# A change to a kernel

A Trainium2 kernel in raw Bass for eight cores. Each change is traced through the code before it is run; then its result is given, and at the end why.

## The inputs

From the reference program:

~~~python
kernel_name = 'mk_vit_tower_d2_tok_img1024_r4_b74220'
~~~

The reference program's inputs, by name, type and shape, before any split over the cores:

~~~text
x: float32 [16, 3, 96, 96]
L0_tok_W1: float32 [768, 256]
L0_tok_b1: float32 [256]
L0_tok_W2: float32 [256, 256]
L0_tok_b2: float32 [256]
L0_attn_qkv_w: float32 [256, 768]
L0_attn_qkv_b: float32 [768]
L0_attn_out_w: float32 [256, 256]
L0_attn_out_b: float32 [256]
L0_attn_w1: float32 [256, 1024]
L0_attn_b1: float32 [1024]
L0_attn_w2: float32 [1024, 256]
L0_attn_b2: float32 [256]
L0_attn_g1: float32 [256]
L0_attn_be1: float32 [256]
L0_attn_g2: float32 [256]
L0_attn_be2: float32 [256]
L0_ffn_shared_up: float32 [2, 128, 256]
L0_ffn_shared_down: float32 [2, 256, 128]
L0_ffn_routed_up: float32 [16, 128, 256]
L0_ffn_routed_down: float32 [16, 256, 128]
L0_ffn_router_w: float32 [16, 256]
L1_attn_Wq: float32 [256, 256]
L1_attn_bq: float32 [256]
L1_attn_Wk: float32 [256, 256]
L1_attn_bk: float32 [256]
L1_attn_Wv: float32 [256, 256]
L1_attn_bv: float32 [256]
L1_attn_Wo: float32 [256, 256]
L1_attn_bo: float32 [256]
L1_ffn_in_proj_w: float32 [4, 768, 256]
L1_ffn_in_proj_b: float32 [4, 768]
L1_ffn_out_proj_w: float32 [4, 256, 256]
L1_ffn_out_proj_b: float32 [4, 256]
L1_ffn_ln1_w: float32 [4, 256]
L1_ffn_ln1_b: float32 [4, 256]
L1_ffn_lin1_w: float32 [4, 1024, 256]
L1_ffn_lin1_b: float32 [4, 1024]
L1_ffn_lin2_w: float32 [4, 256, 1024]
L1_ffn_lin2_b: float32 [4, 256]
L1_ffn_ln2_w: float32 [4, 256]
L1_ffn_ln2_b: float32 [4, 256]
L1_ffn_gate_w: float32 [4, 256]
L1_ffn_gate_b: float32 [4]
~~~

## The kernel

This version passes the check below. Parts that the changes do not touch are left out, as marked.

~~~python
from contextlib import ExitStack
import numpy as np
import concourse.bass as bass
from concourse import mybir
F32 = mybir.dt.float32
ALU = mybir.AluOpType
ACT = mybir.ActivationFunctionType
AX = mybir.AxisListType
P = 128
CORES = 8
IMAGES = 16
IMG = IMAGES // CORES
TOK = 36
T = IMG * TOK
D = 256
C = D // P
HEADS = 16
HD = D // HEADS
PATCH = 768
KP = PATCH // P
FF = 1024
FB = FF // P
W1_PARTS = 3
KW = KP // W1_PARTS
BANK = 512
SHARED, ROUTED, TOPK = 2, 16, 4
MOE = SHARED + ROUTED
EXPERTS, TOP2 = 4, 2
LN_EPS = 1e-5
ATTN_EPS = 1e-6
ROW = 64
PADDED = TOK + ROW
HC = P // HD
HB = HC // 2
STACKS = [3, 3, 3, 3, 2, 2]
STACK = max(STACKS)
STACK_AT = [sum(STACKS[:g]) for g in range(len(STACKS))]
PER_BANK = BANK // P
UP_GROUPS = [(e, min(PER_BANK, MOE - e)) for e in range(0, MOE, PER_BANK)]
WARM = {"load": 4, "norm0": 1, "norm1": 4, "norm2": 6, "heads": 8, "rest": 5, "pieces": 1, "rows": 2, "back": 2,
        "norm4": 8}
def softmax_order():
    return [c * HC + b * HB + s for b in range(2) for c in range(C) for s in range(HB)]
def bias_columns():
    names = [("tok_b1", C), ("g1", C), ("be1", C), ("g2", C), ("be2", C)]
    for e in range(EXPERTS):
        names += [(f"e{e}_bq", C), (f"e{e}_bk", C), (f"e{e}_bv", C), (f"e{e}_b1", FB),
                  (f"e{e}_g1", C), (f"e{e}_be1", C)]
    at, out = 0, {}
    for name, n in names:
        out[name] = (at, n)
        at += n
    return out, at
ROWS = {"tok_b2": D, "l0_qkv_b": 3 * D, "l0_out_b": D, "l0_b1": FF, "l0_b2": D, "l1_qkv_b": 3 * D, "l1_out_b": D,
        "gate_b": EXPERTS}
def row_places():
    at, out = 0, {}
    for name, n in ROWS.items():
        out[name] = slice(at, at + n)
        at += n
    return out, at
# ... lines 62 to 70 left out
    at, source, place = 0, {}, {}
# ... lines 72 to 74 left out
    last = f"e{EXPERTS - 1}_qkv"
# ... lines 76 to 80 left out
HALF = HEADS // 2
FIRST = P // 2
REST = T - FIRST
QUERIES = HALF + 1
PARTS = 2
KEY_SHARE, VALUE_SHARE = 3, 2
PART = HALF // PARTS
MIXED = PART * TOK * HD // D
PIECES = D // HD
MIX_ROWS = IMG * 2 * MIXED
assert PART * TOK * HD == MIXED * D
assert REST * HEADS == P
K_IDENT = 0
K_BLOCK = K_IDENT + P
K_HALF = K_BLOCK + P + HC
K_STACK = K_HALF + HB
K_IMAGE = K_STACK + D
K_FIRST = K_IMAGE + IMG
K_ROLE = K_FIRST + ROUTED
K_SHAPE = K_ROLE + HEADS
# ... lines 101 to 113 left out
def build_tower(nc, patches, weights, biases, rows, residuals, router, gate, be2, constants, out):
# ... lines 115 to 117 left out
    with ExitStack() as ctx:
        def sb(name, shape):
            return ctx.enter_context(nc.sbuf_tensor(name, shape, F32))
        def sem(name):
            return ctx.enter_context(nc.semaphore(name))
        a_bank = [ctx.enter_context(nc.psum_tensor(f"a_bank{i}", [P, BANK], F32)) for i in range(3)]
        s_bank = ctx.enter_context(nc.psum_tensor("s_bank", [P, 2, BANK], F32))
        a_bank += [s_bank[:, 0], s_bank[:, 1]]
        f_bank = [ctx.enter_context(nc.psum_tensor(f"f_bank{i}", [P, BANK], F32)) for i in range(3)]
        w = sb("w", [P, held])
        kc = sb("kc", [P, K_SHAPE])
        bias = sb("bias", [P, nbias])
# ... lines 130 to 142 left out
        minus_half = sb("minus_half", [T, 1])
        rstd = sb("rstd", [T, 2])
        xt = sb("xt", [P, C, T])
        ut = sb("ut", [T, FF])
        hid = sb("hid", [P, FB, T])
        qk = sb("qk", [T, 2 * D])
        den = sb("den", [PADDED, HEADS])
# ... lines 150 to 212 left out
        qt = sb("qt", [P, C, PADDED])
        mx = sb("mx", [PADDED, HEADS])
        on = sb("on", [PADDED, D])
        ot = sb("ot", [P, C, T])
        x1 = sb("x1", [P, C, T])
# ... lines 218 to 224 left out
        norm_centred, norm_ready, norm_ready_act = sem("norm_centred"), sem("norm_ready"), sem("norm_ready_act")
        norm_t_full, norm_t_ready = sem("norm_t_full"), sem("norm_t_ready")
        sum_full = sem("sum_full")
        up_full, up_copied, up_t_full, hid_ready = sem("up_full"), sem("up_copied"), sem("up_t_full"), sem("hid_ready")
        var_ready, rstd_ready = sem("var_ready"), sem("rstd_ready")
        residual_ready = sem("residual_ready")
        half_set, dve_step = sem("half_set"), sem("dve_step")
# ... lines 232 to 251 left out
            sem(n) for n in ("means_ready", "logits_full", "gate_in", "gate_exp", "gate_ready"))
        gate_t_full, gate_t_ready, base_full, base_ready = (
            sem(n) for n in ("gate_t_full", "gate_t_ready", "base_full", "base_ready"))
        first_k_full, first_k_copied = sem("first_k_full"), sem("first_k_copied")
        eqk_full, eqk_copied, ev_full, ev_ready = (sem(n) for n in ("eqk_full", "eqk_copied", "ev_full", "ev_ready"))
        ev_copied, ev_dma = sem("ev_copied"), sem("ev_dma")
        eqk_t_full, q_ready, k_ready = sem("eqk_t_full"), sem("q_ready"), sem("k_ready")
        scores_full, scores_in, exp_ready, p_t_full, p_t_ready = (
            sem(n) for n in ("scores_full", "scores_in", "exp_ready", "p_t_full", "p_t_ready"))
        o_full, o_ready, o_t_full, o_t_ready = (sem(n) for n in ("o_full", "o_ready", "o_t_full", "o_t_ready"))
        attn_full, z1_ready, z1_t_full, x1_ready, x1_b_ready = (
            sem(n) for n in ("attn_full", "z1_ready", "z1_t_full", "x1_ready", "x1_b_ready"))
        eup_full, eup_copied, eup_t_full, relu_act, relu_dve = (
            sem(n) for n in ("eup_full", "eup_copied", "eup_t_full", "relu_act", "relu_dve"))
        gain2_gated, ffn_full, ffn_taken, ffn_centred, acc_ready, out_dma = (
            sem(n) for n in ("gain2_gated", "ffn_full", "ffn_taken", "ffn_centred", "acc_ready", "out_dma"))
        block = ctx.enter_context(nc.Block())
        def weight(name, k, n, cols):
            at = place[name].start + k * n
            return w[:, at + cols.start:at + cols.stop]
        def bc(name, c):
            at = bcol[name][0] + c
            return bias[:, at:at + 1]
        def ident(r, n):
            return kc[r.start:r.stop, K_IDENT + r.start:K_IDENT + r.start + n]
        def qk_banks(e):
            return (f_bank[1], f_bank[0], f_bank[2]) if e == 1 else (a_bank[0], a_bank[1], a_bank[3])
        def up_banks(e):
            if e + 1 < EXPERTS:
                return f_bank[0:2], (f_bank[2], f_bank[0])
            return (a_bank[0], a_bank[2]), (f_bank[2], a_bank[1])
        rows_of = [slice(ROW * i, ROW * i + TOK) for i in range(IMG)]
        toks_of = [slice(TOK * i, TOK * (i + 1)) for i in range(IMG)]
        tokens = slice(0, T)
# ... lines 286 to 288 left out
            def more(self, s, by=1):
                self.n[s.name] = self.n.get(s.name, 0) + by
                self.eng.wait_ge(s, self.n[s.name])
# ... lines 292 to 385 left out
        def _(pe):
            t = Tally(pe)
            def wait_weight(name):
                pe.wait_ge(w_dma[name], 16)
            def project(o, lhs, name, n, cols, kn=C, start=True, stop=True):
                for k in range(kn):
                    last = nc.tensor.matmul(o, lhs[:, k], weight(name, k, n, cols),
                                            start=start and k == 0, stop=stop and k == kn - 1)
                return last
            def transpose_tokens(o, src, n=C):
                for c in range(n):
                    last = nc.tensor.transpose(o[:, T * c:T * (c + 1)], src[:, P * c:P * (c + 1)], ident(tokens, T))
                return last
            def stay_warm(o, wait):
                for _ in range(WARM[wait]):
                    nc.tensor.matmul(o[:, 0:P], zeros[:], zeros[:], start=True, stop=True)
            def add_bias(o, name, cols=slice(None)):
                return nc.tensor.matmul(o, first_row[:, 0:o.shape[0]], row[:, rowat[name]][:, cols], start=True, stop=False)
            def add_residual(o, src, start=False):
                t.more(residual_ready)
                nc.tensor.matmul(o, ident(tokens, T), src, start=start, stop=False)
            def norm_transposed():
                for c in range(C):
                    t.more([norm_ready, norm_ready_act][c])
                    nc.tensor.transpose([a_bank[1], a_bank[3]][c][:, 0:T], z[:, P * c:P * (c + 1)], ident(tokens, T)
                                        ).then_inc(norm_t_full, 1)
# ... lines 412 to 458 left out
                    last = nc.tensor.matmul(f_bank[0][ROW * i:ROW * i + n, (P + HC) * c:(P + HC) * (c + 1)],
                                            xt[:, c, TOK * i:TOK * i + n], kv[:, c, i], start=True, stop=True)
            last.then_inc(y_full, 1)
            add_bias(up_bank[0][0:T, :], "l0_b1", slice(0, BANK))
            pe.wait_ge(y_ready, 1)
            for c in range(C):
                last = nc.tensor.transpose(a_bank[1][:, PADDED * c:PADDED * (c + 1)], y[:, P * c:P * (c + 1)],
                                           ident(slice(0, PADDED), PADDED))
            last.then_inc(y_t_full, 1)
            wait_weight("l0_out")
            pe.wait_ge(y_t_ready, IMG)
            project(total, xt, "l0_out", D, slice(0, D), start=False).then_inc(sum_full, 1)
            add_bias(up_bank[1][0:T, :], "l0_b1", slice(BANK, FF))
            stay_warm(f_bank[2], "norm1")
            norm_transposed()
            pe.wait_ge(residual_ready, 2)
            add_bias(total, "l0_b2")
            wait_weight("l0_up")
            t.more(norm_t_ready, C)
            def ffn_up(b, k):
                last = nc.tensor.matmul(up_bank[b][0:T, :], xt[:, k], weight("l0_up", k, FF, slice(BANK * b, BANK * (b + 1))),
                                        start=False, stop=k == C - 1)
                if k == C - 1:
                    last.then_inc(up_full, 1)
            def ffn_transpose(b):
                pe.wait_ge(up_copied, b + 1)
                transpose_tokens([f_bank[2], f_bank[0]][b], ut[:, BANK * b:], FB // 2).then_inc(up_t_full, 1)
            def ffn_down(first, stop):
                for k in range(first, stop):
                    pe.wait_ge(hid_ready, k // (FB // 2) + 1)
                    last = nc.tensor.matmul(total, hid[:, k], weight("l0_down", k, D, slice(0, D)),
                                            start=False, stop=k == FB - 1)
                return last
            for k in range(C):
                ffn_up(0, k)
            ffn_up(1, 0)
            ffn_transpose(0)
            ffn_up(1, 1)
            add_residual(total, h[:])
            wait_weight("l0_down")
            ffn_down(0, 2)
            ffn_transpose(1)
            ffn_down(2, FB).then_inc(sum_full, 1)
            stay_warm(f_bank[0], "norm2")
            norm_transposed()
            add_residual(total, h[:], start=True)
# ... lines 505 to 594 left out
            pe.wait_ge(mix_ready, PARTS)
            project(total, xt, "l1_out", D, slice(0, D), start=False).then_inc(sum_full, 1)
            stay_warm(f_bank[0], "norm4")
            norm_transposed()
            t.more(norm_t_ready, C)
            def project_qk(e):
                wait_weight(f"e{e}_qkv")
                project(qk_banks(e)[0][0:T, :], xt, f"e{e}_qkv", 3 * D, slice(0, 2 * D)).then_inc(eqk_full, 1)
            def project_first_v(i):
                pe.wait_ge(stacked, 1)
                for k in range(C):
                    last = nc.tensor.matmul(a_bank[2][0:STACK * TOK, D * i:D * (i + 1)],
                                            xt3[:, IMG * k + i].rearrange("p s t -> p (s t)"),
                                            weight("e0_qkv", k, 3 * D, slice(2 * D, 3 * D)),
                                            start=k == 0, stop=k == C - 1)
                if i == IMG - 1:
                    last.then_inc(ev_full, 1)
            def project_v(e):
                project(a_bank[2][0:T, 0:D], xt, f"e{e}_qkv", 3 * D, slice(2 * D, 3 * D)).then_inc(ev_full, 1)
            def transpose_qk(e):
                pe.wait_ge(eqk_copied, e + 1)
                _, q_t, k_t = qk_banks(e)
                transpose_tokens(k_t, qk[:, D:]).then_inc(eqk_t_full, 1)
                transpose_tokens(q_t, qk).then_inc(eqk_t_full, 1)
            def scores(e):
                if e == 0:
                    pe.wait_ge(pads_zero, 2)
                else:
                    pe.wait_ge(attn_taken, e)
                pe.wait_ge(k_ready, C * (e + 1))
                for c in range(C):
                    pe.wait_ge(q_ready, C * e + c + 1)
                    for i in range(IMG):
                        for b in range(2):
                            r = slice(P // 2 * b, P // 2 * (b + 1))
                            last = nc.tensor.matmul(s_bank[ROW * i:ROW * (i + 1), b, HB * TOK * c:HB * TOK * (c + 1)],
                                                    qt[r, c, TOK * i:TOK * i + ROW], kx[r, c, :, toks_of[i]],
                                                    start=True, stop=True)
                            if c == C - 1 and i == IMG - 1:
                                last.then_inc(scores_full, 1)
            def transpose_probs(e):
                pe.wait_ge(exp_ready, e + 1)
                for g, n in enumerate(STACKS):
                    o = a_bank[g // 4][0:n * TOK, PADDED * (g % 4):PADDED * (g % 4 + 1)]
                    last = nc.tensor.transpose(o, ex[:, STACK_AT[g]:STACK_AT[g] + n].rearrange("p n k -> p (n k)"),
                                               ident(slice(0, PADDED), PADDED))
                    if g in (3, len(STACKS) - 1):
                        last.then_inc(p_t_full, 1)
            def probs_values(e):
                pe.wait_ge(ev_ready, e + 1)
                if e == 1:
                    pe.wait_ge(base_ready, 1)
                for g, n in enumerate(STACKS):
                    if g in (0, 4):
                        pe.wait_ge(p_t_ready, 2 * e + g // 4 + 1)
                    f = slice(HD * STACK_AT[g], HD * (STACK_AT[g] + n))
                    for i in range(IMG):
                        last = nc.tensor.matmul(a_bank[2][rows_of[i], f], pt[0:n * TOK, g, rows_of[i]],
                                                v_stack[0:n * TOK, i, f], start=True, stop=True)
                last.then_inc(o_full, 1)
            def transpose_out(e):
                pe.wait_ge(o_ready, IMG * (e + 1))
                for c in range(C):
                    last = nc.tensor.transpose(a_bank[3][:, PADDED * c:PADDED * (c + 1)], on[:, P * c:P * (c + 1)],
                                               ident(slice(0, PADDED), PADDED))
                last.then_inc(o_t_full, 1)
            def project_out(e):
                wait_weight(f"e{e}_out")
                o, last = a_bank[4][0:T, 0:D], e == EXPERTS - 1
                if last:
                    nc.tensor.matmul(o, ident(tokens, T), x_ob[:, e], start=True, stop=False)
                for k in range(C):
                    pe.wait_ge(o_t_ready, C * e + k + 1)
                    product = nc.tensor.matmul(o, ot[:, k], weight(f"e{e}_out", k, D, slice(0, D)),
                                               start=k == 0 and not last, stop=k == C - 1)
                product.then_inc(attn_full, 1)
            def transpose_z1(e):
                pe.wait_ge(z1_ready, e + 1)
                transpose_tokens(f_bank[2], z).then_inc(z1_t_full, 1)
            def up(e, b, first=0, stop=C):
                wait_weight(f"e{e}_up")
                if b and 0 < e < EXPERTS - 1:
                    pe.wait_ge(ffn_taken, e)
                for k in range(first, stop):
                    pe.wait_ge(x1_ready, C * e + k + 1)
                    product = nc.tensor.matmul(up_banks(e)[0][b][0:T, :], x1[:, k],
                                               weight(f"e{e}_up", k, FF, slice(BANK * b, BANK * (b + 1))),
                                               start=k == 0, stop=k == C - 1)
                if stop == C:
                    product.then_inc(eup_full, 1)
            def transpose_up(e, b):
                pe.wait_ge(eup_copied, 2 * e + b + 1)
                transpose_tokens(up_banks(e)[1][b], ut[:, BANK * b:], FB // 2).then_inc(eup_t_full, 1)
            def down(e, first, stop):
                wait_weight(f"e{e}_down")
                o, last = f_bank[1][0:T, 0:D], e == EXPERTS - 1
                for k in range(first, stop):
                    pe.wait_ge([relu_dve, relu_act][k // (FB // 2)], FB // 2 * e + k % (FB // 2) + 1)
                    product = nc.tensor.matmul(o, hid[:, k], weight(f"e{e}_down", k, D, slice(0, D)),
                                               start=k == 0 and not last, stop=k == FB - 1)
                if stop == FB:
                    product.then_inc(ffn_full, 1)
            def finish_attention(n, e):
                if n + 1 < EXPERTS:
                    down(e, 0, 3)
                    transpose_out(n)
                    if n + 2 < EXPERTS:
                        project_qk(n + 2)
                    else:
                        project_v(n + 1)
                    project_out(n)
                    if n + 2 < EXPERTS:
                        project_v(n + 1)
                    transpose_qk(n + 1)
                    down(e, 3, FB)
                    transpose_z1(n)
                    scores(n + 1)
                else:
                    down(e, 0, 2)
                    transpose_out(n)
                    project_out(n)
                    down(e, 2, FB - 1)
                    transpose_z1(n)
                    down(e, FB - 1, FB)
            wait_weight("e0_qkv")
            project(f_bank[2][0:T, 0:D], xt, "e0_qkv", 3 * D, slice(D, 2 * D)).then_inc(first_k_full, 1)
            project(qk_banks(0)[0][0:T, 0:D], xt, "e0_qkv", 3 * D, slice(0, D)).then_inc(eqk_full, 1)
            pe.wait_ge(first_k_copied, 1)
            transpose_tokens(qk_banks(0)[2], qk[:, D:]).then_inc(eqk_t_full, 1)
            add_bias(f_bank[0][0:T, 0:EXPERTS], "gate_b")
            pe.wait_ge(means_ready, 1)
            for c in range(C):
                last = nc.tensor.matmul(f_bank[0][0:T, 0:EXPERTS], xm_t[:, c].rearrange("p i t -> p (i t)"), gt[:, c],
                                        start=False, stop=c == C - 1)
            last.then_inc(logits_full, 1)
            pe.wait_ge(eqk_copied, 1)
            transpose_tokens(qk_banks(0)[1], qk).then_inc(eqk_t_full, 1)
            project_first_v(0)
            scores(0)
            project_first_v(1)
            project_qk(1)
            transpose_probs(0)
            probs_values(0)
            pe.wait_ge(gate_in, 1)
            transpose_qk(1)
            transpose_out(0)
            project_v(1)
            project_out(0)
            project_qk(2)
            scores(1)
            transpose_z1(0)
            pe.wait_ge(ev_copied, 1)
# ... lines 747 to 749 left out
            for e in range(EXPERTS):
                n = e + 1
                up(e, 0)
                if e == 0:
                    pe.wait_ge(eqk_copied, 3)
                    pe.wait_ge(gate_ready, 1)
                    nc.tensor.transpose(a_bank[0][0:EXPERTS, 0:T], gw[:], ident(tokens, T)).then_inc(gate_t_full, 1)
                if n < EXPERTS:
                    up(e, 1)
                    if e == 0:
                        pe.wait_ge(gate_t_ready, 1)
                        nc.tensor.matmul(base, gw_t[:], be2_rows[:], start=False, stop=True).then_inc(base_full, 1)
                    transpose_probs(n)
                    transpose_up(e, 0)
                    transpose_up(e, 1)
                    probs_values(n)
                    finish_attention(n, e)
                else:
                    up(e, 1, 0, 1)
                    transpose_up(e, 0)
                    up(e, 1, 1, C)
                    pe.wait_ge(x1_b_ready, e + 1)
                    nc.tensor.matmul(f_bank[1][0:T, 0:D], ident(tokens, T), x1_b, start=True, stop=False)
                    down(e, 0, 1)
                    transpose_up(e, 1)
                    down(e, 1, FB)
        @block.scalar
        def _(act_e):
            t = Tally(act_e)
# ... lines 779 to 785 left out
            def features(o, c):
                return o[:, T * c:T * (c + 1)]
# ... lines 788 to 791 left out
            def norm_taken(g=None, b=None):
                scale_chunk()
                t.more(norm_t_full)
                if g:
                    a.activation(xt[:, 0], features(a_bank[1], 0), ACT.Identity, scale=bc(g, 0), bias=bc(b, 0)
                                 ).then_inc(norm_t_ready, 1)
                else:
                    a.activation(xt[:, 0], features(a_bank[1], 0), ACT.Copy).then_inc(norm_t_ready, 1)
                t.more(norm_t_full)
# ... lines 801 to 818 left out
            nc.scalar.preload_act_table_set("gelu_and_others")
            for b in range(2):
                act_e.wait_ge(up_full, b + 1)
                a.activation(ut[:, BANK * b:BANK * (b + 1)], [f_bank[1], a_bank[0]][b][0:T, :], ACT.Copy
                             ).then_inc(up_copied, 1)
                act_e.wait_ge(up_t_full, b + 1)
                f = slice(FB // 2 * b, FB // 2 * (b + 1))
                a.activation(hid[:, f].rearrange("p f t -> p (f t)"), [f_bank[2], f_bank[0]][b][:, 0:FB // 2 * T], ACT.Gelu
                             ).then_inc(hid_ready, 1)
            norm_taken()
            nc.scalar.preload_act_table_set("exp_and_others")
            act_e.wait_ge(router_in, 1)
            a.activation(probs[:], a_bank[3][0:T, 0:ROUTED], ACT.Exp, bias=lim[:, 0:1]).then_inc(router_exp, 1)
            moe_bank = [f_bank[0], f_bank[1], f_bank[2], a_bank[4], a_bank[0]]
            for g, (e, n) in enumerate(UP_GROUPS):
# ... lines 834 to 882 left out
            rows_taken(1)
            norm_taken()
            def queries(e):
                act_e.wait_ge(eqk_t_full, 2 * e + 2)
                if e == 0:
                    act_e.wait_ge(pads_zero, 2)
                for c in range(C):
                    a.activation(qt[:, c, 0:T], features(qk_banks(e)[1], c), ACT.Identity, bias=bc(f"e{e}_bq", c)
                                 ).then_inc(q_ready, 1)
            def exponentials(e):
                act_e.wait_ge(scores_in, e + 1)
                a.activation(ex[:], ex[:], ACT.Exp, scale=HD ** -0.5).then_inc(exp_ready, 1)
# ... lines 895 to 902 left out
            def outputs_t(e):
                act_e.wait_ge(o_t_full, e + 1)
                for c in range(C):
                    o_t = a_bank[3][:, PADDED * c:PADDED * c + ROW * IMG].rearrange("p (i r) -> p i r", r=ROW)[:, :, 0:TOK]
                    a.activation(ot[:, c].rearrange("p (i t) -> p i t", t=TOK), o_t, ACT.Identity,
                                 bias=bc(f"e{e}_bv", c)).then_inc(o_t_ready, 1)
            def affine1(e):
                act_e.wait_ge(z1_t_full, e + 1)
                for c in range(C):
                    a.activation(x1[:, c], features(f_bank[2], c), ACT.Identity, scale=bc(f"e{e}_g1", c),
                                 bias=bc(f"e{e}_be1", c)).then_inc(x1_ready, 1)
            def copy_qk(e):
                act_e.wait_ge(eqk_full, e + 1)
                act_e.wait_ge(eqk_t_full, 2 * e)
                a.activation(qk[:], qk_banks(e)[0][0:T, :], ACT.Copy).then_inc(eqk_copied, 1)
            def copy_v(e):
                act_e.wait_ge(ev_full, e + 1)
                if e > 1:
                    act_e.wait_ge(ev_dma, 16 * IMG * STACK * (e - 1))
                a.activation(v_tok, a_bank[2][0:T, 0:D], ACT.Copy).then_inc(ev_copied, 1)
            def up_copy(e, b):
                act_e.wait_ge(eup_full, 2 * e + b + 1)
                a.activation(ut[:, BANK * b:BANK * (b + 1)], up_banks(e)[0][b][0:T, :], ACT.Copy
                             ).then_inc(eup_copied, 1)
            def relus(e):
                act_e.wait_ge(eup_t_full, 2 * e + 2)
                for j in range(FB // 2):
                    a.activation(hid[:, FB // 2 + j], features(up_banks(e)[1][1], j), ACT.Relu, bias=bc(f"e{e}_b1", FB // 2 + j)
                                 ).then_inc(relu_act, 1)
            def finish_attention(n):
                outputs_t(n)
                if n + 1 < EXPERTS:
                    copy_v(n + 1)
                    queries(n + 1)
                if n + 2 < EXPERTS:
                    copy_qk(n + 2)
                affine1(n)
            act_e.wait_ge(eqk_full, 1)
            a.activation(qk[:, 0:D], qk_banks(0)[0][0:T, 0:D], ACT.Copy).then_inc(eqk_copied, 1)
            queries(0)
            exponentials(0)
            probs_t(0)
            copy_qk(1)
            act_e.wait_ge(gate_in, 1)
            a.activation(gw[:], gw[:], ACT.Exp).then_inc(gate_exp, 1)
            act_e.wait_ge(scores_full, 2)
            queries(1)
            outputs_t(0)
            copy_v(1)
            affine1(0)
            copy_qk(2)
            for e in range(EXPERTS):
                n = e + 1
                if n < EXPERTS:
                    exponentials(n)
                up_copy(e, 0)
                if e == 0:
                    act_e.wait_ge(gate_t_full, 1)
                    a.activation(gw_t[:], a_bank[0][0:EXPERTS, 0:T], ACT.Copy).then_inc(gate_t_ready, 1)
                up_copy(e, 1)
                if e == 0:
                    act_e.wait_ge(base_full, 1)
                    a.activation(acc[:], a_bank[2][0:T, 0:D], ACT.Copy).then_inc(base_ready, 1)
                if n < EXPERTS:
                    probs_t(n)
# ... lines 968 to 971 left out
        def _(dve):
# ... lines 973 to 991 left out
            def norm_taken(g=None, b=None):
                t.more(norm_t_full, C)
                if g:
                    v.tensor_scalar(xt[:, 1], a_bank[3][:, 0:T], bc(g, 1), bc(b, 1), ALU.mult, ALU.add
                                    ).then_inc(norm_t_ready, 1)
                else:
                    v.tensor_copy(xt[:, 1], a_bank[3][:, 0:T]).then_inc(norm_t_ready, 1)
# ... lines 999 to 1141 left out
            def values(e):
# ... lines 1143 to 1150 left out
                v.tensor_tensor(v_stack[:], copies,
                                kc[0:m, K_STACK:K_IMAGE].unsqueeze(1).to_broadcast([m, IMG, D]), ALU.mult
                                ).then_inc(ev_ready, 1)
            def keys(e):
                dve.wait_ge(eqk_t_full, 2 * e + 1)
                for c in range(C):
                    kt = qk_banks(e)[2][:, T * c:T * (c + 1)]
                    v.scalar_tensor_tensor(kx[:, c], kt.unsqueeze(1).to_broadcast([P, HB, T]), bc(f"e{e}_bk", c),
                                           kc[:, K_HALF:K_STACK].unsqueeze(2).to_broadcast([P, HB, T]),
                                           ALU.add, ALU.mult).then_inc(k_ready, 1)
            def shift_scores(e):
                dve.wait_ge(scores_full, 2 * (e + 1))
# ... lines 1163 to 1176 left out
                                    a_bank[2][r, 0:D].rearrange("p (n d) -> p n d", d=HD),
                                    mx[r].unsqueeze(2).to_broadcast([TOK, HEADS, HD]), ALU.mult).then_inc(o_ready, 1)
            def relus(e):
                dve.wait_ge(eup_t_full, 2 * e + 1)
                for j in range(FB // 2):
                    v.tensor_scalar(hid[:, j], up_banks(e)[1][0][:, T * j:T * (j + 1)], bc(f"e{e}_b1", j),
                                    0.0, ALU.add, ALU.max).then_inc(relu_dve, 1)
            def norms(n, e=None):
                if n < EXPERTS:
# ... lines 1186 to 1217 left out
                v.scalar_tensor_tensor(acc[:], xe[:], rstd[:, 1:2], acc[:], ALU.mult, ALU.add).then_inc(acc_ready, 1)
            dve.wait_ge(pads_zero, 2)
            v.memset(lg[:], -3e38)
            dve.wait_ge(first_k_full, 1)
            v.tensor_copy(qk[:, D:], f_bank[2][0:T, 0:D]).then_inc(first_k_copied, 1)
            keys(0)
            shift_scores(0)
            values(0)
# ... lines 1226 to 1255 left out
def head_columns(order):
    return np.concatenate([np.arange(HD * n, HD * (n + 1)) for n in order])
def kernel(**inputs):
# ... lines 1259 to 1272 left out
    w["l1_qkv"] = np.concatenate([a[f"L1_attn_W{n}"].T for n in "qkv"], axis=1)
    w["l1_out"] = a["L1_attn_Wo"].T
    vectors = {"tok_b1": a["L0_tok_b1"], "g1": a["L0_attn_g1"], "be1": a["L0_attn_be1"],
               "g2": a["L0_attn_g2"], "be2": a["L0_attn_be2"]}
    for e in range(EXPERTS):
        f = {n: a[f"L1_ffn_{n}"][e] for n in ("in_proj_w", "in_proj_b", "out_proj_w", "out_proj_b", "lin1_w", "lin1_b",
                                              "lin2_w", "lin2_b", "ln1_w", "ln1_b")}
# ... lines 1280 to 1285 left out
    source, _, _, _ = weight_pieces()
    bcol, _ = bias_columns()
    row = {"tok_b2": a["L0_tok_b2"], "l0_qkv_b": a["L0_attn_qkv_b"], "l0_out_b": a["L0_attn_out_b"],
           "l0_b1": a["L0_attn_b1"], "l0_b2": a["L0_attn_b2"],
           "l1_qkv_b": np.concatenate([a["L1_attn_bq"], a["L1_attn_bk"], a["L1_attn_bv"]]),
           "l1_out_b": a["L1_attn_bo"], "gate_b": a["L1_ffn_gate_b"]}
    shared = {
# ... lines 1293 to 1304 left out
    args = [nc.dram_tensor(k, v.shape, mybir.dt.from_np(v.dtype), kind="ExternalInput").ap() for k, v in maps[0].items()]
    out = nc.dram_tensor("out", (T, D), F32, kind="ExternalOutput").ap()
# ... lines 1307 to 1311 left out
~~~

## The check

Each version is built for the chip and then run in the instruction-level simulator with its race detector on. The run must end, and the outputs must be finite and agree with the reference within bounds. A version can fail by a data race, a semaphore race, a deadlock, NaN or inf, wrong values, a read of memory that it has not written, or a refusal by the build. The simulator fills memory that was never written with NaN and refuses most reads of bytes that still belong to an earlier tile.

## Change 1, to the kernel above

~~~diff
--- before.py
+++ after.py
@@ -37,12 +37,13 @@
 STACK_AT = [sum(STACKS[:g]) for g in range(len(STACKS))]
 PER_BANK = BANK // P
 UP_GROUPS = [(e, min(PER_BANK, MOE - e)) for e in range(0, MOE, PER_BANK)]
+TILE = 64
 WARM = {"load": 4, "norm0": 1, "norm1": 4, "norm2": 6, "heads": 8, "rest": 5, "pieces": 1, "rows": 2, "back": 2,
         "norm4": 8}
 def softmax_order():
     return [c * HC + b * HB + s for b in range(2) for c in range(C) for s in range(HB)]
 def bias_columns():
-    names = [("tok_b1", C), ("g1", C), ("be1", C), ("g2", C), ("be2", C)]
+    names = [("tok_b1", C), ("g1", C), ("be1", C), ("g2", C), ("be2", C), ("l0_b1", FB)]
     for e in range(EXPERTS):
         names += [(f"e{e}_bq", C), (f"e{e}_bk", C), (f"e{e}_bv", C), (f"e{e}_b1", FB),
                   (f"e{e}_g1", C), (f"e{e}_be1", C)]
@@ -51,7 +52,7 @@
         out[name] = (at, n)
         at += n
     return out, at
-ROWS = {"tok_b2": D, "l0_qkv_b": 3 * D, "l0_out_b": D, "l0_b1": FF, "l0_b2": D, "l1_qkv_b": 3 * D, "l1_out_b": D,
+ROWS = {"tok_b2": D, "l0_qkv_b": 3 * D, "l0_out_b": D, "l0_b2": D, "l1_qkv_b": 3 * D, "l1_out_b": D,
         "gate_b": EXPERTS}
 def row_places():
     at, out = 0, {}
@@ -143,7 +144,6 @@
         minus_half = sb("minus_half", [T, 1])
         rstd = sb("rstd", [T, 2])
         xt = sb("xt", [P, C, T])
-        ut = sb("ut", [T, FF])
         hid = sb("hid", [P, FB, T])
         qk = sb("qk", [T, 2 * D])
         den = sb("den", [PADDED, HEADS])
@@ -225,7 +225,7 @@
         norm_centred, norm_ready, norm_ready_act = sem("norm_centred"), sem("norm_ready"), sem("norm_ready_act")
         norm_t_full, norm_t_ready = sem("norm_t_full"), sem("norm_t_ready")
         sum_full = sem("sum_full")
-        up_full, up_copied, up_t_full, hid_ready = sem("up_full"), sem("up_copied"), sem("up_t_full"), sem("hid_ready")
+        up_full, hid_ready = sem("up_full"), sem("hid_ready")
         var_ready, rstd_ready = sem("var_ready"), sem("rstd_ready")
         residual_ready = sem("residual_ready")
         half_set, dve_step = sem("half_set"), sem("dve_step")
@@ -252,17 +252,15 @@
             sem(n) for n in ("means_ready", "logits_full", "gate_in", "gate_exp", "gate_ready"))
         gate_t_full, gate_t_ready, base_full, base_ready = (
             sem(n) for n in ("gate_t_full", "gate_t_ready", "base_full", "base_ready"))
-        first_k_full, first_k_copied = sem("first_k_full"), sem("first_k_copied")
-        eqk_full, eqk_copied, ev_full, ev_ready = (sem(n) for n in ("eqk_full", "eqk_copied", "ev_full", "ev_ready"))
+        ev_full, ev_ready = sem("ev_full"), sem("ev_ready")
         ev_copied, ev_dma = sem("ev_copied"), sem("ev_dma")
-        eqk_t_full, q_ready, k_ready = sem("eqk_t_full"), sem("q_ready"), sem("k_ready")
+        k_full, q_full, q_ready, k_ready = sem("k_full"), sem("q_full"), sem("q_ready"), sem("k_ready")
         scores_full, scores_in, exp_ready, p_t_full, p_t_ready = (
             sem(n) for n in ("scores_full", "scores_in", "exp_ready", "p_t_full", "p_t_ready"))
         o_full, o_ready, o_t_full, o_t_ready = (sem(n) for n in ("o_full", "o_ready", "o_t_full", "o_t_ready"))
         attn_full, z1_ready, z1_t_full, x1_ready, x1_b_ready = (
             sem(n) for n in ("attn_full", "z1_ready", "z1_t_full", "x1_ready", "x1_b_ready"))
-        eup_full, eup_copied, eup_t_full, relu_act, relu_dve = (
-            sem(n) for n in ("eup_full", "eup_copied", "eup_t_full", "relu_act", "relu_dve"))
+        eup_full, relu_act, relu_dve = (sem(n) for n in ("eup_full", "relu_act", "relu_dve"))
         gain2_gated, ffn_full, ffn_taken, ffn_centred, acc_ready, out_dma = (
             sem(n) for n in ("gain2_gated", "ffn_full", "ffn_taken", "ffn_centred", "acc_ready", "out_dma"))
         block = ctx.enter_context(nc.Block())
@@ -274,12 +272,11 @@
             return bias[:, at:at + 1]
         def ident(r, n):
             return kc[r.start:r.stop, K_IDENT + r.start:K_IDENT + r.start + n]
-        def qk_banks(e):
-            return (f_bank[1], f_bank[0], f_bank[2]) if e == 1 else (a_bank[0], a_bank[1], a_bank[3])
-        def up_banks(e):
-            if e + 1 < EXPERTS:
-                return f_bank[0:2], (f_bank[2], f_bank[0])
-            return (a_bank[0], a_bank[2]), (f_bank[2], a_bank[1])
+        def q_bank(e):
+            return f_bank[0] if e == 1 else a_bank[1]
+        def k_bank(e):
+            return f_bank[2] if e == 1 else a_bank[3]
+        eup_bank = [f_bank[0], f_bank[2]]
         rows_of = [slice(ROW * i, ROW * i + TOK) for i in range(IMG)]
         toks_of = [slice(TOK * i, TOK * (i + 1)) for i in range(IMG)]
         tokens = slice(0, T)
@@ -392,6 +389,14 @@
                     last = nc.tensor.matmul(o, lhs[:, k], weight(name, k, n, cols),
                                             start=start and k == 0, stop=stop and k == kn - 1)
                 return last
+            def project_transposed(o, rhs, name, n, first, blocks):
+                for j in range(blocks):
+                    for k in range(C):
+                        for s in range(0, P, TILE):
+                            at = first + P * j + s
+                            last = nc.tensor.matmul(o[s:s + TILE, T * j:T * (j + 1)], weight(name, k, n, slice(at, at + TILE)),
+                                                    rhs[:, k], start=k == 0, stop=k == C - 1)
+                return last
             def transpose_tokens(o, src, n=C):
                 for c in range(n):
                     last = nc.tensor.transpose(o[:, T * c:T * (c + 1)], src[:, P * c:P * (c + 1)], ident(tokens, T))
@@ -459,7 +464,6 @@
                     last = nc.tensor.matmul(f_bank[0][ROW * i:ROW * i + n, (P + HC) * c:(P + HC) * (c + 1)],
                                             xt[:, c, TOK * i:TOK * i + n], kv[:, c, i], start=True, stop=True)
             last.then_inc(y_full, 1)
-            add_bias(up_bank[0][0:T, :], "l0_b1", slice(0, BANK))
             pe.wait_ge(y_ready, 1)
             for c in range(C):
                 last = nc.tensor.transpose(a_bank[1][:, PADDED * c:PADDED * (c + 1)], y[:, P * c:P * (c + 1)],
@@ -468,37 +472,21 @@
             wait_weight("l0_out")
             pe.wait_ge(y_t_ready, IMG)
             project(total, xt, "l0_out", D, slice(0, D), start=False).then_inc(sum_full, 1)
-            add_bias(up_bank[1][0:T, :], "l0_b1", slice(BANK, FF))
             stay_warm(f_bank[2], "norm1")
             norm_transposed()
             pe.wait_ge(residual_ready, 2)
             add_bias(total, "l0_b2")
             wait_weight("l0_up")
             t.more(norm_t_ready, C)
-            def ffn_up(b, k):
-                last = nc.tensor.matmul(up_bank[b][0:T, :], xt[:, k], weight("l0_up", k, FF, slice(BANK * b, BANK * (b + 1))),
-                                        start=False, stop=k == C - 1)
-                if k == C - 1:
-                    last.then_inc(up_full, 1)
-            def ffn_transpose(b):
-                pe.wait_ge(up_copied, b + 1)
-                transpose_tokens([f_bank[2], f_bank[0]][b], ut[:, BANK * b:], FB // 2).then_inc(up_t_full, 1)
-            def ffn_down(first, stop):
-                for k in range(first, stop):
-                    pe.wait_ge(hid_ready, k // (FB // 2) + 1)
-                    last = nc.tensor.matmul(total, hid[:, k], weight("l0_down", k, D, slice(0, D)),
-                                            start=False, stop=k == FB - 1)
-                return last
-            for k in range(C):
-                ffn_up(0, k)
-            ffn_up(1, 0)
-            ffn_transpose(0)
-            ffn_up(1, 1)
+            for b in range(2):
+                project_transposed(up_bank[b], xt, "l0_up", FF, BANK * b, FB // 2).then_inc(up_full, 1)
             add_residual(total, h[:])
             wait_weight("l0_down")
-            ffn_down(0, 2)
-            ffn_transpose(1)
-            ffn_down(2, FB).then_inc(sum_full, 1)
+            for k in range(FB):
+                pe.wait_ge(hid_ready, k + 1)
+                last = nc.tensor.matmul(total, hid[:, k], weight("l0_down", k, D, slice(0, D)),
+                                        start=False, stop=k == FB - 1)
+            last.then_inc(sum_full, 1)
             stay_warm(f_bank[0], "norm2")
             norm_transposed()
             add_residual(total, h[:], start=True)
@@ -597,9 +585,11 @@
             stay_warm(f_bank[0], "norm4")
             norm_transposed()
             t.more(norm_t_ready, C)
-            def project_qk(e):
+            def project_k(e):
                 wait_weight(f"e{e}_qkv")
-                project(qk_banks(e)[0][0:T, :], xt, f"e{e}_qkv", 3 * D, slice(0, 2 * D)).then_inc(eqk_full, 1)
+                project_transposed(k_bank(e), xt, f"e{e}_qkv", 3 * D, D, C).then_inc(k_full, 1)
+            def project_q(e):
+                project_transposed(q_bank(e), xt, f"e{e}_qkv", 3 * D, 0, C).then_inc(q_full, 1)
             def project_first_v(i):
                 pe.wait_ge(stacked, 1)
                 for k in range(C):
@@ -611,11 +601,6 @@
                     last.then_inc(ev_full, 1)
             def project_v(e):
                 project(a_bank[2][0:T, 0:D], xt, f"e{e}_qkv", 3 * D, slice(2 * D, 3 * D)).then_inc(ev_full, 1)
-            def transpose_qk(e):
-                pe.wait_ge(eqk_copied, e + 1)
-                _, q_t, k_t = qk_banks(e)
-                transpose_tokens(k_t, qk[:, D:]).then_inc(eqk_t_full, 1)
-                transpose_tokens(q_t, qk).then_inc(eqk_t_full, 1)
             def scores(e):
                 if e == 0:
                     pe.wait_ge(pads_zero, 2)
@@ -671,23 +656,15 @@
             def transpose_z1(e):
                 pe.wait_ge(z1_ready, e + 1)
                 transpose_tokens(f_bank[2], z).then_inc(z1_t_full, 1)
-            def up(e, b, first=0, stop=C):
+            def up(e, b):
                 wait_weight(f"e{e}_up")
-                if b and 0 < e < EXPERTS - 1:
-                    pe.wait_ge(ffn_taken, e)
-                for k in range(first, stop):
-                    pe.wait_ge(x1_ready, C * e + k + 1)
-                    product = nc.tensor.matmul(up_banks(e)[0][b][0:T, :], x1[:, k],
-                                               weight(f"e{e}_up", k, FF, slice(BANK * b, BANK * (b + 1))),
-                                               start=k == 0, stop=k == C - 1)
-                if stop == C:
-                    product.then_inc(eup_full, 1)
-            def transpose_up(e, b):
-                pe.wait_ge(eup_copied, 2 * e + b + 1)
-                transpose_tokens(up_banks(e)[1][b], ut[:, BANK * b:], FB // 2).then_inc(eup_t_full, 1)
+                pe.wait_ge(x1_ready, C * (e + 1))
+                project_transposed(eup_bank[b], x1, f"e{e}_up", FF, BANK * b, FB // 2).then_inc(eup_full, 1)
             def down(e, first, stop):
                 wait_weight(f"e{e}_down")
                 o, last = f_bank[1][0:T, 0:D], e == EXPERTS - 1
+                if e and first == 0 and not last:
+                    pe.wait_ge(ffn_taken, e)
                 for k in range(first, stop):
                     pe.wait_ge([relu_dve, relu_act][k // (FB // 2)], FB // 2 * e + k % (FB // 2) + 1)
                     product = nc.tensor.matmul(o, hid[:, k], weight(f"e{e}_down", k, D, slice(0, D)),
@@ -698,14 +675,10 @@
                 if n + 1 < EXPERTS:
                     down(e, 0, 3)
                     transpose_out(n)
-                    if n + 2 < EXPERTS:
-                        project_qk(n + 2)
-                    else:
-                        project_v(n + 1)
+                    project_q(n + 1)
+                    project_v(n + 1)
                     project_out(n)
-                    if n + 2 < EXPERTS:
-                        project_v(n + 1)
-                    transpose_qk(n + 1)
+                    project_k(n + 1)
                     down(e, 3, FB)
                     transpose_z1(n)
                     scores(n + 1)
@@ -716,31 +689,25 @@
                     down(e, 2, FB - 1)
                     transpose_z1(n)
                     down(e, FB - 1, FB)
-            wait_weight("e0_qkv")
-            project(f_bank[2][0:T, 0:D], xt, "e0_qkv", 3 * D, slice(D, 2 * D)).then_inc(first_k_full, 1)
-            project(qk_banks(0)[0][0:T, 0:D], xt, "e0_qkv", 3 * D, slice(0, D)).then_inc(eqk_full, 1)
-            pe.wait_ge(first_k_copied, 1)
-            transpose_tokens(qk_banks(0)[2], qk[:, D:]).then_inc(eqk_t_full, 1)
+            project_k(0)
+            project_q(0)
             add_bias(f_bank[0][0:T, 0:EXPERTS], "gate_b")
             pe.wait_ge(means_ready, 1)
             for c in range(C):
                 last = nc.tensor.matmul(f_bank[0][0:T, 0:EXPERTS], xm_t[:, c].rearrange("p i t -> p (i t)"), gt[:, c],
                                         start=False, stop=c == C - 1)
             last.then_inc(logits_full, 1)
-            pe.wait_ge(eqk_copied, 1)
-            transpose_tokens(qk_banks(0)[1], qk).then_inc(eqk_t_full, 1)
             project_first_v(0)
             scores(0)
             project_first_v(1)
-            project_qk(1)
+            project_k(1)
             transpose_probs(0)
             probs_values(0)
             pe.wait_ge(gate_in, 1)
-            transpose_qk(1)
+            project_q(1)
             transpose_out(0)
             project_v(1)
             project_out(0)
-            project_qk(2)
             scores(1)
             transpose_z1(0)
             pe.wait_ge(ev_copied, 1)
@@ -751,7 +718,6 @@
                 n = e + 1
                 up(e, 0)
                 if e == 0:
-                    pe.wait_ge(eqk_copied, 3)
                     pe.wait_ge(gate_ready, 1)
                     nc.tensor.transpose(a_bank[0][0:EXPERTS, 0:T], gw[:], ident(tokens, T)).then_inc(gate_t_full, 1)
                 if n < EXPERTS:
@@ -760,19 +726,14 @@
                         pe.wait_ge(gate_t_ready, 1)
                         nc.tensor.matmul(base, gw_t[:], be2_rows[:], start=False, stop=True).then_inc(base_full, 1)
                     transpose_probs(n)
-                    transpose_up(e, 0)
-                    transpose_up(e, 1)
                     probs_values(n)
                     finish_attention(n, e)
                 else:
-                    up(e, 1, 0, 1)
-                    transpose_up(e, 0)
-                    up(e, 1, 1, C)
+                    up(e, 1)
                     pe.wait_ge(x1_b_ready, e + 1)
+                    pe.wait_ge(ffn_taken, e)
                     nc.tensor.matmul(f_bank[1][0:T, 0:D], ident(tokens, T), x1_b, start=True, stop=False)
-                    down(e, 0, 1)
-                    transpose_up(e, 1)
-                    down(e, 1, FB)
+                    down(e, 0, FB)
         @block.scalar
         def _(act_e):
             t = Tally(act_e)
@@ -819,12 +780,10 @@
             nc.scalar.preload_act_table_set("gelu_and_others")
             for b in range(2):
                 act_e.wait_ge(up_full, b + 1)
-                a.activation(ut[:, BANK * b:BANK * (b + 1)], [f_bank[1], a_bank[0]][b][0:T, :], ACT.Copy
-                             ).then_inc(up_copied, 1)
-                act_e.wait_ge(up_t_full, b + 1)
-                f = slice(FB // 2 * b, FB // 2 * (b + 1))
-                a.activation(hid[:, f].rearrange("p f t -> p (f t)"), [f_bank[2], f_bank[0]][b][:, 0:FB // 2 * T], ACT.Gelu
-                             ).then_inc(hid_ready, 1)
+                for j in range(FB // 2):
+                    k = FB // 2 * b + j
+                    a.activation(hid[:, k], features([f_bank[1], a_bank[0]][b], j), ACT.Gelu, bias=bc("l0_b1", k)
+                                 ).then_inc(hid_ready, 1)
             norm_taken()
             nc.scalar.preload_act_table_set("exp_and_others")
             act_e.wait_ge(router_in, 1)
@@ -883,11 +842,11 @@
             rows_taken(1)
             norm_taken()
             def queries(e):
-                act_e.wait_ge(eqk_t_full, 2 * e + 2)
+                act_e.wait_ge(q_full, e + 1)
                 if e == 0:
                     act_e.wait_ge(pads_zero, 2)
                 for c in range(C):
-                    a.activation(qt[:, c, 0:T], features(qk_banks(e)[1], c), ACT.Identity, bias=bc(f"e{e}_bq", c)
+                    a.activation(qt[:, c, 0:T], features(q_bank(e), c), ACT.Identity, bias=bc(f"e{e}_bq", c)
                                  ).then_inc(q_ready, 1)
             def exponentials(e):
                 act_e.wait_ge(scores_in, e + 1)
@@ -911,38 +870,25 @@
                 for c in range(C):
                     a.activation(x1[:, c], features(f_bank[2], c), ACT.Identity, scale=bc(f"e{e}_g1", c),
                                  bias=bc(f"e{e}_be1", c)).then_inc(x1_ready, 1)
-            def copy_qk(e):
-                act_e.wait_ge(eqk_full, e + 1)
-                act_e.wait_ge(eqk_t_full, 2 * e)
-                a.activation(qk[:], qk_banks(e)[0][0:T, :], ACT.Copy).then_inc(eqk_copied, 1)
             def copy_v(e):
                 act_e.wait_ge(ev_full, e + 1)
                 if e > 1:
                     act_e.wait_ge(ev_dma, 16 * IMG * STACK * (e - 1))
                 a.activation(v_tok, a_bank[2][0:T, 0:D], ACT.Copy).then_inc(ev_copied, 1)
-            def up_copy(e, b):
-                act_e.wait_ge(eup_full, 2 * e + b + 1)
-                a.activation(ut[:, BANK * b:BANK * (b + 1)], up_banks(e)[0][b][0:T, :], ACT.Copy
-                             ).then_inc(eup_copied, 1)
             def relus(e):
-                act_e.wait_ge(eup_t_full, 2 * e + 2)
+                act_e.wait_ge(eup_full, 2 * e + 2)
                 for j in range(FB // 2):
-                    a.activation(hid[:, FB // 2 + j], features(up_banks(e)[1][1], j), ACT.Relu, bias=bc(f"e{e}_b1", FB // 2 + j)
+                    a.activation(hid[:, FB // 2 + j], features(eup_bank[1], j), ACT.Relu, bias=bc(f"e{e}_b1", FB // 2 + j)
                                  ).then_inc(relu_act, 1)
             def finish_attention(n):
                 outputs_t(n)
                 if n + 1 < EXPERTS:
                     copy_v(n + 1)
                     queries(n + 1)
-                if n + 2 < EXPERTS:
-                    copy_qk(n + 2)
                 affine1(n)
-            act_e.wait_ge(eqk_full, 1)
-            a.activation(qk[:, 0:D], qk_banks(0)[0][0:T, 0:D], ACT.Copy).then_inc(eqk_copied, 1)
             queries(0)
             exponentials(0)
             probs_t(0)
-            copy_qk(1)
             act_e.wait_ge(gate_in, 1)
             a.activation(gw[:], gw[:], ACT.Exp).then_inc(gate_exp, 1)
             act_e.wait_ge(scores_full, 2)
@@ -950,16 +896,13 @@
             outputs_t(0)
             copy_v(1)
             affine1(0)
-            copy_qk(2)
             for e in range(EXPERTS):
                 n = e + 1
                 if n < EXPERTS:
                     exponentials(n)
-                up_copy(e, 0)
                 if e == 0:
                     act_e.wait_ge(gate_t_full, 1)
                     a.activation(gw_t[:], a_bank[0][0:EXPERTS, 0:T], ACT.Copy).then_inc(gate_t_ready, 1)
-                up_copy(e, 1)
                 if e == 0:
                     act_e.wait_ge(base_full, 1)
                     a.activation(acc[:], a_bank[2][0:T, 0:D], ACT.Copy).then_inc(base_ready, 1)
@@ -1152,9 +1095,9 @@
                                 kc[0:m, K_STACK:K_IMAGE].unsqueeze(1).to_broadcast([m, IMG, D]), ALU.mult
                                 ).then_inc(ev_ready, 1)
             def keys(e):
-                dve.wait_ge(eqk_t_full, 2 * e + 1)
+                dve.wait_ge(k_full, e + 1)
                 for c in range(C):
-                    kt = qk_banks(e)[2][:, T * c:T * (c + 1)]
+                    kt = k_bank(e)[:, T * c:T * (c + 1)]
                     v.scalar_tensor_tensor(kx[:, c], kt.unsqueeze(1).to_broadcast([P, HB, T]), bc(f"e{e}_bk", c),
                                            kc[:, K_HALF:K_STACK].unsqueeze(2).to_broadcast([P, HB, T]),
                                            ALU.add, ALU.mult).then_inc(k_ready, 1)
@@ -1177,9 +1120,9 @@
                                     a_bank[2][r, 0:D].rearrange("p (n d) -> p n d", d=HD),
                                     mx[r].unsqueeze(2).to_broadcast([TOK, HEADS, HD]), ALU.mult).then_inc(o_ready, 1)
             def relus(e):
-                dve.wait_ge(eup_t_full, 2 * e + 1)
+                dve.wait_ge(eup_full, 2 * e + 1)
                 for j in range(FB // 2):
-                    v.tensor_scalar(hid[:, j], up_banks(e)[1][0][:, T * j:T * (j + 1)], bc(f"e{e}_b1", j),
+                    v.tensor_scalar(hid[:, j], eup_bank[0][:, T * j:T * (j + 1)], bc(f"e{e}_b1", j),
                                     0.0, ALU.add, ALU.max).then_inc(relu_dve, 1)
             def norms(n, e=None):
                 if n < EXPERTS:
@@ -1218,8 +1161,6 @@
                 v.scalar_tensor_tensor(acc[:], xe[:], rstd[:, 1:2], acc[:], ALU.mult, ALU.add).then_inc(acc_ready, 1)
             dve.wait_ge(pads_zero, 2)
             v.memset(lg[:], -3e38)
-            dve.wait_ge(first_k_full, 1)
-            v.tensor_copy(qk[:, D:], f_bank[2][0:T, 0:D]).then_inc(first_k_copied, 1)
             keys(0)
             shift_scores(0)
             values(0)
@@ -1273,7 +1214,7 @@
     w["l1_qkv"] = np.concatenate([a[f"L1_attn_W{n}"].T for n in "qkv"], axis=1)
     w["l1_out"] = a["L1_attn_Wo"].T
     vectors = {"tok_b1": a["L0_tok_b1"], "g1": a["L0_attn_g1"], "be1": a["L0_attn_be1"],
-               "g2": a["L0_attn_g2"], "be2": a["L0_attn_be2"]}
+               "g2": a["L0_attn_g2"], "be2": a["L0_attn_be2"], "l0_b1": a["L0_attn_b1"]}
     for e in range(EXPERTS):
         f = {n: a[f"L1_ffn_{n}"][e] for n in ("in_proj_w", "in_proj_b", "out_proj_w", "out_proj_b", "lin1_w", "lin1_b",
                                               "lin2_w", "lin2_b", "ln1_w", "ln1_b")}
@@ -1286,7 +1227,7 @@
     source, _, _, _ = weight_pieces()
     bcol, _ = bias_columns()
     row = {"tok_b2": a["L0_tok_b2"], "l0_qkv_b": a["L0_attn_qkv_b"], "l0_out_b": a["L0_attn_out_b"],
-           "l0_b1": a["L0_attn_b1"], "l0_b2": a["L0_attn_b2"],
+           "l0_b2": a["L0_attn_b2"],
            "l1_qkv_b": np.concatenate([a["L1_attn_bq"], a["L1_attn_bk"], a["L1_attn_bv"]]),
            "l1_out_b": a["L1_attn_bo"], "gate_b": a["L1_ffn_gate_b"]}
     shared = {
~~~

### Trace

1. The diff, hunk by hunk.
 - `TILE = 64` is new. `bias_columns` gains `("l0_b1", FB)`, 8 columns of `bias`. `ROWS` loses `l0_b1`.
 - `ut` goes, as do `up_copied`, `up_t_full`, `first_k_*`, `eqk_*`, `eup_copied` and `eup_t_full`; `k_full` and `q_full` arrive.
 - `qk_banks` and `up_banks` become `q_bank` (f0 for e=1, else a1), `k_bank` (f2 for e=1, else a3) and `eup_bank` = f0, f2.
 - `project_transposed` writes features on partitions, in 64-column tiles.
 - The layer-0 FFN writes `up_bank` transposed; ScalarE applies Gelu with bias, eight `hid_ready` increments.
 - `project_qk`/`transpose_qk` become `project_k`/`project_q`; `up` loses its copy and transposes; the `ffn_taken` wait moves to `down` and to the last expert's branch.
 - ScalarE and VectorE wait on the new semaphores; the host adds `l0_b1` to `vectors`.

2. Operands of `project_transposed`. `weight(...)` gives [128, 64] as stationary, `rhs[:, k]` is [128, 72] moving, output `o[s:s+64, 72j:72j+72]`. Contraction 128, M=64, N=72. Output starts at partition 0 or 64. Four blocks take 288 columns, inside 512 of one bank. Columns: `at = first + 128j + s`; for `first = BANK*b`, j=3, s=64: 512b+448 to 512b+512. Legal. For K, `first = D`, up to 512; for Q 0 to 256.

3. Do the `start=True` flags destroy earlier groups? Order per j: k=0 s=0 start, k=0 s=64 start, k=1 s=0 accumulate, k=1 s=64 accumulate. The Trainium skill's PSUM page says a first matmul clears bits over its bank and the quadrants it writes. s=0 covers quadrants 0–1, s=64 covers 2–3, so the interleaved starts are disjoint. The j=1 start clears j=0's bits only after j=0's k=1 matmul has been issued, and no later matmul touches j=0's columns. Data stays. Sums are right.

4. Concurrent column tiles. Outputs at 0 and 64 are different column tiles writing disjoint partitions of one bank; both use all 128 rows, so there is one row tile. The PSUM page permits different column tiles in one bank. Matmuls complete in program order, so the increment on the last one covers all.

5. Layer-0 FFN. ScalarE reads `[f_bank[1], a_bank[0]][b]`, as the old copy did with the `up_bank` rows. The old bias matmuls preceded the projections in those banks; now the first touch is later on the queue, after `t.more(norm_t_ready, C)`, so no earlier hazard is brought forward. `up_full` reaches 1, then 2; ScalarE waits b+1. Each activation reads 72 columns and writes `hid[:, k]`, `hid_ready` up to 8; TensorE waits k+1. `l0_b1` weights per feature 128k+p: `bc("l0_b1", k)` has the same layout as `e{e}_b1`. Does another engine touch f1 during Gelu b=0? TensorE is then writing a0 for b=1, a different bank. `total` must not be f1 or a0: the old code also held it while those banks were in use. `stay_warm(f_bank[0], "norm2")` touches f0, no reader there. After the down projection, moe_bank includes f1 and a0, but those come after all Gelus through `hid_ready` 8. Is any left-out line still naming `ut`? Printed uses are all removed; lines 130–142 and others are unprinted, and no visible line uses it.

6. Expert 0 start. `project_k(0)` writes a3, `project_q(0)` writes a1, after `norm_transposed` used a1 and a3 as its targets. Those are read by ScalarE (a1) and VectorE (a3) in `norm_taken`; `t.more(norm_t_ready, C)` waits both. Closed. `stay_warm(f_bank[0])` then add_bias f0 as before. `keys(0)` waits `k_full` 1, reads a3 while TensorE writes a1: different banks. `queries(0)` waits `q_full` 1, reads a1 while TensorE is at f0 and a2. `project_first_v` in a2. `scores(0)` waits `k_ready` 2, `q_ready`.

7. Expert 1: `project_k(1)` writes f2. Previous f2 uses: the removed `first_k` copy; before that, in the printed lines, the MoE bank with its reader earlier than the norm chain. `project_q(1)` writes f0, after `gate_in`, which protects the logits in f0. Old `transpose_qk(1)` put q in f0 under the same wait. `keys(1)` waits `k_full` 2; `queries(1)` `q_full` 2. `transpose_probs(0)` writes a0 and a1 (`a_bank[g // 4]`): a1 was read by `queries(0)`, whose `q_ready` 2 `scores(0)` awaited. `transpose_out(0)` writes a3: `keys(0)` read it; `k_ready` 2 awaited. 

8. `transpose_z1(0)` writes f2, which `keys(1)` reads. `scores(1)` before it waits `k_ready` 4. `up(0,0)` writes f0: `queries(1)` read it; `scores(1)` waits `q_ready` 4. `up(0,1)` writes f2, which `affine1(0)` reads: `up` waits `x1_ready` C*(e+1) = 2, both reads done. This wait stands in `up(e, 0)` too.

9. The old `pe.wait_ge(eqk_copied, 3)` guarded a0 before the gate transpose, since qk(2) occupied a0. Now a0's last content is `transpose_probs(0)`, read by `probs_t(0)`; `probs_values(0)` waits `p_t_ready`, so it is read. Then `transpose_probs(1)` overwrites a0 after `gate_t_ready` 1. It also writes a1, last read by `queries(0)`.

10. Loop trip e=0, n=1. `up(0,0)` f0, `up(0,1)` f2, `transpose_probs(1)`, `probs_values(1)`, then `finish_attention(1, 0)`: `down(0,0,3)` into f1; what last held f1? Formerly the second half of the e=0 up projection, written by `up(0, 1)`. Now it holds results from before expert 0, all taken. Then `transpose_out(1)` a3, `project_q(2)` a1, `project_v(2)` a2, `project_out(1)`, `project_k(2)` a3. a1's `p_t` reads: does `probs_values(1)` guarantee them? It waits `2e+g//4+1`, up to 4. Yes. a3: `project_k(2)` overwrites `transpose_out(1)`; `project_out(1)` first waits `o_t_ready` C*1+2 = 4, both reads of a3 by ScalarE. Closed. a2: `project_v(2)` follows `transpose_out(1)`, which waits `o_ready` IMG*2, so VectorE has read a2.

11. `down(e,3,FB)` then `transpose_z1(n)` writes f2. Readers of f2 for e: ScalarE relus; `down` to k=7 waits `relu_act` 4(e+1). Closed. The last branch: `down(e, 2, FB-1)` covers k up to 6, so `relu_act` only 4e+3; `transpose_z1(n)` then writes f2 before `down(e, FB-1, FB)`. ScalarE's fourth relu, j=3, reads `eup_bank[1]` = f2 columns 216–288. This occurs for n=3, e=2. In the earlier code, `up_banks(2)[1]` was (f2, f0): ScalarE's relus read f0 and VectorE's read f2, so the second half's last read was not of f2. Now it is f2. Does `z1_ready` order it?

12. `transpose_z1(3)` waits `z1_ready` 4, made by VectorE after the norm of expert 3's attention, which needs `attn_full` 4 from `project_out(3)`, which needs `o_t_ready` 8 from ScalarE's `outputs_t(3)`. If ScalarE calls relus(2) before finish_attention(3), queue order puts the last relu earlier: `down(e, 0, 2)` precedes `transpose_out(3)` on TensorE, but that concerns only `relu_dve`. The ScalarE order is in lines 968–971 left out, though `down(e, 3, FB)` for other e is before `affine1`. The skill states that ScalarE's queue is strict FIFO, and its calls must place relus either before or after `finish_attention`. If after, then e=2's `affine1(3)` would wait `z1_t_full`, which needs `transpose_z1(3)`; for n=1, e=0, `transpose_z1` follows `down(0,3,FB)` needing `relu_act`, while `affine1(1)` inside `finish_attention` waits on it: a deadlock, also in the passing code. Hence relus(e) precedes `finish_attention(n)` in the loop. Then `outputs_t(3)` comes after relus(2) on a strict FIFO engine whose outputs come in order, and `o_t_ready` reaches TensorE through VectorE. Whether an in-order completion is accepted as ordering by the detector: the increments of one FIFO engine come in order, so `o_t_ready` 8 follows the last relu's read. This closes it.

13. VectorE and f0: `relus(e)` reads f0 at `eup_full` 2e+1 while TensorE may write f2. Next writer of f0 is `up(e+1, 0)`, after `down(e,...)` waited `relu_dve` 4(e+1). ScalarE waits 2e+2. `down(0,0,3)` needs `relu_dve` 1..3 with no ScalarE dependence.

14. `ffn_taken` and f1. `down(e,0,3)` for e=1,2 has `e and first == 0 and not last`, waits 1, 2 before the start write. For e=3 the branch waits `ffn_taken` 3 before the identity matmul. The old e=3 code had no such wait; does `ffn_taken` reach 3? It is VectorE's, in left-out `norms`; the old waits were only 1 and 2. If the increment is once per expert with e+1 < EXPERTS at least, three come before e=3. `norms(n, e)` for e=2 evacuates `ffn_full` 3; the `x1_b_ready` wait e+1 already sits before. An increment guarded for e=2 would be odd, since none is printed. Could VectorE order create a cycle? Trip e=2 norms(3,2) ends before relus(3), and needs `ffn_full` 3, which TensorE issued earlier. No cycle.

15. hid: relus(e+1) overwrite `hid` after `eup_full` 2e+3, which lies behind `down(e)` on TensorE. x1: `affine1(n)` writes x1 after `z1_t_full`, behind `up(e,1)`. qt: `queries(n+1)` waits `q_full` n+2, issued after `scores(n)`. kx: `keys(2)` waits `k_full` 3, issued after `scores(1)`. Both previous reads are complete.

16. Deadlock check of ScalarE, trip 0: `exponentials(1)`, gate copy, base copy, `probs_t(1)`, relus, `outputs_t(1)`, `copy_v(2)`, `queries(2)`, `affine1(1)`. TensorE supplies `q_full` 3 and `ev_full` before `project_out(1)`. `project_k(2)` needs only ScalarE's `outputs_t`. `scores(2)` needs `k_ready` 6 from VectorE after `project_k(2)`, and that is available before `down(0,3,FB)`. For e0 base: `base_full` waits on `gate_t_ready`, printed ahead. No cycle among the printed lines.

17. Host data. `vectors` gains `l0_b1` and `row` loses it, matching `bcol` and `rowat`. Bias grows 8 columns (32 bytes) while `ut` frees 4 KiB per partition.

18. Weighing. No fault is established. The riskiest access is `transpose_z1(3)` over f2 while the last ScalarE relu of e=2 reads it, closed by `pe.wait_ge(o_t_ready, C * e + k + 1)` behind the FIFO order; the unseen `ffn_taken` count is the other residue. The forecast is a pass.

Verdict before the run: it passes the check (chance of passing: 77 in 100).

### Result

The version failed with a data race.

~~~text
RaceCondition: Single-core race (core 0)
READ(w) without proper synchronization with prior op WRITE(w) that updates e2_qkv_dma to 16, but this READ only waited on e2_qkv_dma >= 0. The prior op is SDMA packets on HWDGE queue of SP (qSPDynamicHW) engines 0,1,2,3,4,5,6,7,8,9,10,11,12,13,14,15 (#33 on engine 0).
Prior Instruction I-85 :  SP DMACopy out=[dt.float32@w_set+31744:[[37888, 128], [1, 1536]]] in=[dt.float32@in_weights_set+31744:[[44032, 128], [1, 1536]]] queue=qSPDynamicHW mode=Copy oob_is_err=True cce_op=AluOpType.bypass single_packet=False ant_dge_precooked=True  update:S[e2_qkv_dma]+=16
Current Instruction I-723 :  PE Matmult out=[dt.float32@a_bank1_set:[[512, 64], [1, 72]]] in=[dt.float32@xt_set:[[144, 128], [1, 72]], dt.float32@w_set+31744:[[37888, 128], [1, 64]]] start_tensor_calc=True stop_tensor_calc=False tile_size=(128, 64) tile_position=(0, 0) 
~~~

## Trying a fix

The message says that PE's I-723 reads `w_set+31744` while the SP DMA I-85, which brings `e2_qkv_dma` to 16, is not waited for (>= 0). The read is 64 weight columns into `a_bank1_set`, with `xt` moving: the first matmul of `project_q(2)`. Only `project_k` holds `wait_weight(f"e{e}_qkv")`. For experts 0 and 1 the K projection comes first, but the new `finish_attention` issues `project_q(n + 1)` and `project_v(n + 1)` before `project_k(n + 1)`, so experts 2 and 3 read ahead of the wait. The repair has to put the wait before the Q projection on the TensorE queue. Placed inside `project_q`, it covers both experts and the V projection behind it, and keeps the new order. `project_k` keeps its own wait for experts 0 and 1.

~~~diff
--- before.py
+++ after.py
@@ -590,4 +590,5 @@
                 project_transposed(k_bank(e), xt, f"e{e}_qkv", 3 * D, D, C).then_inc(k_full, 1)
             def project_q(e):
+                wait_weight(f"e{e}_qkv")
                 project_transposed(q_bank(e), xt, f"e{e}_qkv", 3 * D, 0, C).then_inc(q_full, 1)
             def project_first_v(i):
~~~

With the wait at the head of `project_q`, every QKV weight read of experts 2 and 3 follows a wait for 16; for experts 0 and 1 the wait is already met. The loads depend on no result of these projections in the printed lines, so a cycle is unlikely. The remaining risk is a fault that the race hid: the unprinted count of `ffn_taken` for the last expert, or `transpose_z1(3)` over `f_bank[2]` against the last relu. Both look ordered, so a pass is favoured. Chance of passing: 82 in 100.

The patched version passed the check.

The pass confirms that the missing wait before `project_q` was the fault; the patched version was not run on a chip. The patch cures it. For experts 0 and 1 the added wait repeats the one in `project_k` and is already met. Nothing of the change is given up. A `wait_weight` before `project_q(n + 1)` in `finish_attention` would also do, as `project_v(n + 1)` follows it.

## Why change 1 failed

The Trainium skill's DMA page gives the rule: only the full completion increment shows that the data has landed. Before the change, for experts 1 to 3 `project_qk(e)` opened with `wait_weight(f"e{e}_qkv")` and was issued ahead of that expert's `project_v`, so one wait covered Q, K and V. Expert 0 had its own `wait_weight("e0_qkv")` before its projections. In the change, `project_q(2)` is the first TensorE instruction to read expert 2's QKV weights, and no wait for `e2_qkv` stands before it. A chip could read stale weights too, if the load were late; whether it would be late is not run.

The trace in hindsight. Step 10 went wrong. It wrote out the order "`project_q(2)` a1, `project_v(2)` a2, `project_out(1)`, `project_k(2)` a3" and tested only the PSUM banks. It assumed the weights were in SBUF and never asked which instruction first waits for `e2_qkv`. Step 1 recorded the split of `project_qk` without noting that its `wait_weight` went to one half. Step 16 repeated the omission, saying that `project_k(2)` "needs only ScalarE's `outputs_t`": that projection also opens with the wait for the `e2_qkv` load.

Step 12 also errs: `o_t_ready` does not reach TensorE "through VectorE". ScalarE's activation in `outputs_t` increments it and `project_out` waits on it directly. Step 9 is wrong that a1 was "last read by `queries(0)`": `transpose_probs(0)` puts groups 4 and 5 there (`a_bank[g // 4]`), so the last read is of those, and `probs_values(0)` waits for it through `p_t_ready`. Step 14 names `down(e,0,3)` for e = 2 as well, where the last branch of `finish_attention` calls `down(e, 0, 2)`; the `ffn_taken` wait still applies, since `first` is 0. The f2 access that steps 11 and 12 suspected stands unchanged in the patched version, which the check accepts.

To carry over. When one function that begins with a DMA wait is split and its halves are called in different orders, find for each call sequence the first read of the loaded bytes and check that the wait comes before it on that engine.
